# A change to a kernel

A Trainium2 kernel in Tile. Each change is traced through the code before it is run; then its result is given, and at the end why.

## The inputs

From the reference program:

~~~python
kernel_name = 'mk_perceiver_d2_seqx_r4_8e91da'
~~~

The reference program's inputs, by name, type and shape:

~~~text
x: float32 [32, 64, 256]
ctx_1024: float32 [32, 1601, 256]
mask_BxS2_ik0: int32 [32, 1601]
L0_xattn_wq: float32 [256, 256]
L0_xattn_bq: float32 [256]
L0_xattn_wk: float32 [256, 256]
L0_xattn_bk: float32 [256]
L0_xattn_wv: float32 [256, 256]
L0_xattn_bv: float32 [256]
L0_xattn_wo: float32 [256, 256]
L0_xattn_bo: float32 [256]
L0_attn_basis_q: float32 [32, 256]
L0_attn_phase_q: float32 [256, 32]
L0_attn_amp_q: float32 [256, 32]
L0_attn_basis_k: float32 [32, 256]
L0_attn_phase_k: float32 [256, 32]
L0_attn_amp_k: float32 [256, 32]
L0_attn_basis_v: float32 [32, 256]
L0_attn_phase_v: float32 [256, 32]
L0_attn_amp_v: float32 [256, 32]
L0_attn_basis_o: float32 [32, 256]
L0_attn_phase_o: float32 [256, 32]
L0_attn_amp_o: float32 [256, 32]
L0_ffn_Wg: float32 [256, 1]
L0_ffn_Wq: float32 [256, 256]
L0_ffn_Wk: float32 [256, 256]
L0_ffn_Wv: float32 [256, 256]
L0_ffn_Wo: float32 [256, 256]
L1_xattn_q_w: float32 [256, 256]
L1_xattn_q_b: float32 [256]
L1_xattn_k_w: float32 [256, 256]
L1_xattn_k_b: float32 [256]
L1_xattn_v_w: float32 [256, 256]
L1_xattn_v_b: float32 [256]
L1_attn_ln_gamma: float32 [256]
L1_attn_ln_beta: float32 [256]
L1_attn_w_qkv: float32 [256, 3072]
L1_attn_w_out: float32 [1024, 256]
L1_attn_log_temp: float32 [1]
L1_ffn_Wq: float32 [256, 512]
L1_ffn_bq: float32 [512]
L1_ffn_bn_gamma: float32 [64]
L1_ffn_bn_beta: float32 [64]
L1_ffn_sub_key0: float32 [32, 32]
L1_ffn_sub_key1: float32 [32, 32]
L1_ffn_expert_down: float32 [256, 256]
L1_ffn_expert_up: float32 [256, 256]
~~~

## The kernel

This version passes the check below. Parts that the changes do not touch are left out, as marked.

~~~python
import math
from contextlib import ExitStack
import concourse.bass as bass
import concourse.tile as tile
from concourse import bass_isa, mybir
from concourse._compat import with_exitstack
from concourse.masks import make_identity
F32 = mybir.dt.float32
F32R = mybir.dt.float32r
BF16 = mybir.dt.bfloat16
I32 = mybir.dt.int32
AF = mybir.ActivationFunctionType
ALU = mybir.AluOpType
AX = mybir.AxisListType
PSUM = bass.MemoryType.PSUM
DRAM = bass.MemoryType.DRAM
P = 128
NB, NQ, D = 32, 64, 256
NT = NB * NQ // P
# ... lines 20 to 26 left out
KG = 3 * P
# ... lines 28 to 31 left out
INNER = 1024
MAGIC = 12582912.0
NEG = -1.0e30
class Kernel:
    def __init__(self, ctx, tc, ins, out):
        self.tc, self.nc, self.ins, self.out = tc, tc.nc, ins, out
        self.flip = 0
        nc = self.nc
        self.const = ctx.enter_context(tc.tile_pool(name="const", bufs=1))
        self.X = self.const.tile([P, NT, D], F32, tag="X", name="X")
# ... lines 42 to 45 left out
        self.mhalf = self.const.tile([P, NT], F32, tag="mhalf", name="mhalf")
        nc.gpsimd.memset(self.mhalf, -0.5)
        self.sc = ctx.enter_context(tc.tile_pool(name="sa1_sc", bufs=1))
        keep = ctx.enter_context(tc.tile_pool(name="keep", bufs=1, space=DRAM))
        self.hd = keep.tile([P, NT, D], F32, tag="hd", name="hd")
        self.wid = keep.tile([2, P, 3 * INNER], BF16, tag="wid", name="wid")
        self.wod = keep.tile([P, 8, D], BF16, tag="wod", name="wod")
        self.mh = self.const.tile([P, NT], F32, tag="mh", name="mh")
    def evac(self, dst, src):
        self.flip ^= 1
        if self.flip:
            self.nc.scalar.copy(dst, src)
        else:
            self.nc.vector.tensor_copy(dst, src)
    def load_natural(self, dst, src):
        self.nc.sync.dma_start(dst, src.rearrange("(n p) m -> p n m", p=P))
    def load_cols(self, pool, src, n, name):
        t = pool.tile([P, n], F32, tag=name, name=name)
        with self.nc.allow_non_contiguous_dma(reason="a bias, once"):
            self.nc.sync.dma_start(t, src.rearrange("(n p) -> p n", p=P))
        return t
    def load_row(self, pool, src, n, name):
        t = pool.tile([P, n], F32, tag=name, name=name)
        self.nc.sync.dma_start(t, src.unsqueeze(0).to_broadcast([P, n]))
        return t
    def load_weight(self, pool, name):
        w = pool.tile([P, 2, D], F32, tag=name, name=name)
        self.load_natural(w, self.ins[name])
        return w
    def load_weight_T(self, pool, ps, name):
        raw = pool.tile([P, 2, D], F32, tag="wraw", name=f"raw_{name}", bufs=2)
        self.load_natural(raw, self.ins[name])
# ... lines 78 to 86 left out
    def inv_sqrt(self, pool, var, eps, name):
        nc = self.nc
        shape = list(var.shape)
        v = pool.tile(shape, F32, tag="isq_v", name=f"{name}_v")
        y = pool.tile(shape, F32, tag="isq_y", name=f"{name}_y")
        t = pool.tile(shape, F32, tag="isq_t", name=f"{name}_t")
# ... lines 93 to 100 left out
    def norm_stats(self, pool, src, name):
        nc = self.nc
        st = pool.tile([P, NT, 6], F32, tag="ln_st", name=f"{name}_st")
        mv = pool.tile([P, NT, 2], F32, tag="ln_mv", name=f"{name}_mv")
        for t in range(NT):
            nc.vector.bn_stats(st[:, t, :], src[:, t, :])
            nc.vector.bn_aggr(mv[:, t, :], st[:, t, :])
        return mv, self.inv_sqrt(pool, mv[:, :, 1], 1e-5, name)
    def layernorm_T(self, pool, ps, dst, name):
        nc = self.nc
        mv, rstd = self.norm_stats(pool, self.X, name)
        for g in range(4):
            xn = pool.tile([P, 4, D], F32, tag="ln_xn", name=f"{name}_xn{g}", bufs=2)
            for i in range(4):
                t = 4 * g + i
                nc.vector.tensor_scalar(
                    xn[:, i, :], self.X[:, t, :], mv[:, t, 0:1], rstd[:, t : t + 1],
                    ALU.subtract, ALU.mult,
                )
            for cc in range(2):
# ... lines 121 to 125 left out
                self.evac(dst[:, cc, g * 512 : (g + 1) * 512], tp)
    def project(self, ps, w, xT, col, n, name):
        t = ps.tile([P, 512], F32, tag="mm", name=name)
        for cc in range(2):
            self.nc.tensor.matmul(
                t[:, :n], w[:, cc, col : col + P], xT[:, cc, :], start=(cc == 0), stop=(cc == 1)
            )
        return t
    def rsqrt(self, pool, var, eps, name):
        nc = self.nc
        shape = list(var.shape)
        v = pool.tile(shape, F32, tag="rq_v", name=f"{name}_v")
        y = pool.tile(shape, F32, tag="rq_y", name=f"{name}_y")
        t = pool.tile(shape, F32, tag="rq_t", name=f"{name}_t")
        nc.gpsimd.tensor_scalar(v, var, eps, None, ALU.add)
        nc.gpsimd.tensor_tensor(y, v, self.mhalf[:, : shape[1]], ALU.pow)
# ... lines 142 to 146 left out
    def split_fp32r(self, pool, src, name, tag):
        nc = self.nc
        hi = pool.tile(list(src.shape), F32R, tag=f"{tag}_hi", name=f"{name}_hi")
        lo = pool.tile(list(src.shape), F32R, tag=f"{tag}_lo", name=f"{name}_lo")
        nc.vector.tensor_copy(hi, src)
        nc.vector.tensor_tensor(lo, src, hi.bitcast(F32), ALU.subtract)
        return hi, lo
    def cosine(self, pool, dst, ph, name, tags):
        nc = self.nc
        shape = list(ph.shape)
# ... lines 157 to 159 left out
        n = pool.tile(shape, F32, tag=tags[0], name=f"{name}_n")
        r = pool.tile(shape, F32, tag=tags[1], name=f"{name}_r")
# ... lines 162 to 168 left out
        nc.scalar.activation(dst, r, AF.Sin)
# ... lines 170 to 173 left out
    def load_x(self, t, n):
        xin = self.ins["x"].rearrange("b q d -> (b q) d").rearrange("(t p) d -> p t d", p=P)
        self.nc.sync.dma_start(self.X[:, t : t + n, :], xin[:, t : t + n, :])
    def biases(self, wp, n, which):
        b = self.WNAMES[n][3]
        got = []
        for x in which:
            full = self.ins[b % x if n else b + x]
            if x == "v":
                got.append(self.load_row(wp, full, D, f"b{x}{n}"))
            else:
                got.append(self.load_cols(wp, full, 2, f"b{x}{n}"))
        return got
    def stream_setup(self, wp, bg, bank):
        nc, ins = self.nc, self.ins
        self.wo = self.load_weight(wp, "L0_xattn_wo")
        self.bo = self.load_row(wp, ins["L0_xattn_bo"], D, "bo0")
# ... lines 191 to 196 left out
        ph = bg.tile([P, 2, 4 * NH], F32, tag="kz", name="ph")
        am = bg.tile([P, 2, 4 * NH], F32, tag="pT", name="am")
        bas = bg.tile([P, D], F32, tag="kT", name="bas")
        for i, x in enumerate("qkvo"):
            sl = slice(i * NH, (i + 1) * NH)
            self.load_natural(ph[:, :, sl], ins[f"L0_attn_phase_{x}"])
            self.load_natural(am[:, :, sl], ins[f"L0_attn_amp_{x}"])
            nc.sync.dma_start(bas[sl], ins[f"L0_attn_basis_{x}"])
            yield
        self.wff = [self.load_weight(wp, f"L0_ffn_W{x}") for x in "qkvo"]
        self.wg = self.load_cols(wp, ins["L0_ffn_Wg"].rearrange("n o -> (n o)"), 2, "wg")
        self.own = wp.tile([P, 8], F32, tag="own", name="own")
        nc.vector.tensor_reduce(
            self.own, self.ident.rearrange("p (h d) -> p h d", d=16), AX.X, ALU.add
# ... lines 211 to 258 left out
        for c0 in (0, half):
            n = min(half, NK - c0)
            mi = bg.tile([NB, half], I32, tag="kz", name=f"mi{c0}")
            nc.sync.dma_start(mi[:, :n], ins["mask_BxS2_ik0"][:, c0 : c0 + n])
            yield
            yield
            mf = bg.tile([NB, half], BF16, tag="pT", name=f"mf{c0}")
            nc.vector.tensor_scalar(mf[:, :n], mi[:, :n], 0.0, NEG, ALU.is_gt, ALU.mult)
            nc.sync.dma_start(self.rows[:, 0, c0 : c0 + n], mf[:, :n])
        yield
    def temperature(self):
        nc, sc = self.nc, self.sc
        lt = sc.tile([P, 1], F32, tag="lt", name="sa1_lt")
        nc.sync.dma_start(lt, self.ins["L1_attn_log_temp"].unsqueeze(0).to_broadcast([P, 1]))
        yield
        yield
        temp = self.exact_exp(sc, lt, "sa1_ex")
        yield
        tr = sc.tile([P, 1], F32, tag="tr", name="sa1_tr")
        tg = sc.tile([P, 1], F32, tag="tg", name="sa1_tg")
        nc.vector.tensor_scalar(temp, temp, 4096.0, None, ALU.mult)
        nc.vector.tensor_scalar(tr, temp, MAGIC, None, ALU.add)
        nc.vector.tensor_scalar(tr, tr, MAGIC, None, ALU.subtract)
        nc.vector.tensor_tensor(tg, tr, temp, ALU.is_gt)
        nc.vector.tensor_tensor(tr, tr, tg, ALU.subtract)
        nc.vector.tensor_scalar(temp, tr, 1.0 / 4096.0, None, ALU.mult)
        self.temp = temp
        yield
    def affine_grids(self, bg):
        nc = self.nc
        self.gb = []
        for i, x in enumerate(("gamma", "beta")):
            row = self.wo[:, i, :]
            nc.sync.dma_start(
                row, self.ins[f"L1_attn_ln_{x}"].unsqueeze(0).to_broadcast([P, D])
            )
            yield
            yield
            m = self.sc.tile([P, 1], F32, tag="gb_m", name=f"sa1_{x}_m")
# ... lines 298 to 304 stand in the diff
            self.gb.append(row)
            yield
# ... lines 307 to 314 stand in the diff
                self.ins[which][i * P : (i + 2) * P, :].rearrange("(n p) m -> p n m", p=P),
                self.wod[:, i : i + 2, :],
# ... lines 317 to 332 stand in the diff
    def weight_grid(self, which, got):
        m = self.all_max(self.sc, got, f"{which}_am")
# ... lines 335 to 349 stand in the diff
            nc.sync.dma_start(dst, r)
# ... lines 351 to 357 stand in the diff
            mv = small.tile([P, 2, 2], F32, tag="mv", name=f"{name}_mv")
            nc.vector.bn_stats(st[:, 0, :], src)
            nc.vector.bn_aggr(mv[:, 0, :], st[:, 0, :])
            rstd = self.rsqrt(small, mv[:, 0:1, 1], 1e-5, name)
            yield
            nc.vector.tensor_scalar(h, src, mv[:, 0, 0:1], rstd, ALU.subtract, ALU.mult)
        nc.gpsimd.tensor_tensor(h, h, self.gb[0], ALU.mult)
        nc.gpsimd.tensor_tensor(h, h, self.gb[1], ALU.add)
        yield
        yield
        nc.vector.tensor_reduce(
            self.mh[:, t : t + 1], h, AX.X, ALU.max, apply_absolute_value=True
        )
        nc.sync.dma_start(self.hd[:, t, :], h)
        yield
    def stream(self):
        nc, tc, ins = self.nc, self.tc, self.ins
        with ExitStack() as ctx:
            def pool(tag, bufs=1, **kw):
                return ctx.enter_context(tc.tile_pool(name=f"st_{tag}", bufs=bufs, **kw))
            wp = pool("wp")
            dram = pool("dram", space=DRAM)
            inp = pool("in", 2)
            kq = pool("kq", 2)
            kp_ = pool("kst", 3)
            vp_ = pool("v", 2)
            pt = pool("pt", 3)
            small = pool("s", 4)
            work = pool("w", 2)
            bg = pool("bg", 1)
# ... lines 388 to 404 left out
            def normed(g, name):
                x = self.X[:, 2 * g : 2 * g + 2, :]
                st = small.tile([P, 2, 6], F32, tag="st", name=f"{name}_st{g}")
                mv = small.tile([P, 2, 2], F32, tag="mv", name=f"{name}_mv{g}")
# ... lines 409 to 411 left out
                rstd = self.rsqrt(small, mv[:, :, 1], 1e-5, f"{name}_rs{g}")
# ... lines 413 to 427 left out
                xT = bg.tile([P, 2, 2 * P], F32, tag="xT", name=f"{name}_xT{g}")
                nc.scalar.copy(xT, tp.rearrange("p (c n) -> p c n", c=2))
                yield
                return xT
            def project(dst, w, xT, name):
                t = bank(name).rearrange("p (c n) -> p c n", c=2)
                for oc in range(2):
                    for cc in range(2):
                        nc.tensor.matmul(
                            t[:, oc, :], w[:, cc, oc * P : (oc + 1) * P], xT[:, cc, :],
# ... lines 438 to 441 left out
            def queries(n, g):
                name = f"xa{n}"
                if g == 0 and n == 1:
                    self.load_natural(self.wq, ins[self.WNAMES[n][0]])
                xT = yield from normed(g, name)
                qp = project(None, self.wq, xT, f"{name}_qp{g}")
# ... lines 448 to 466 left out
                for s, part in enumerate(QPARTS):
                    nc.sync.dma_start(
                        q[16 * s : 16 * s + 16], qd[part].rearrange("(h d) n -> d h n", d=16)
                    )
                if n == 1:
                    nc.gpsimd.memset(q[96:97], 1.0)
                qsts[NG * n + g] = q
                yield
            def heads_out(raw, name, f=""):
                tp = bank(f"{name}_ot").rearrange("p (h d) -> p h d", d=32)
                for q4 in range(4):
                    nc.tensor.transpose(
                        tp[:, 4 * q4 : 4 * q4 + 4, :].rearrange("p h d -> p (h d)"),
                        raw[:, 2 * q4 : 2 * q4 + 2, :].rearrange("p b q -> p (b q)"), self.ident,
                    )
                rs = small.tile([P, 16], F32, tag="rs", name=f"{name}_rc")
                nc.vector.reciprocal(rs, tp[:, :, 16])
                o = bg.tile([P, 16, 16], F32, tag=f + "o", name=f"{name}_o")
                nc.vector.tensor_tensor(
                    o, tp[:, :, :16], rs.unsqueeze(2).to_broadcast([P, 16, 16]), ALU.mult
                )
                yield
                return o.rearrange("p h d -> p (h d)")
            def flipped(o, name, f=""):
                tp = bank(f"{name}_oT").rearrange("p (c n) -> p c n", n=P)
                for c in range(2):
                    nc.tensor.transpose(tp[:, c, :], o[:, c * P : (c + 1) * P], self.ident)
                oT = bg.tile([P, 2, P], F32, tag=f + "oT", name=f"{name}_oTs")
                nc.scalar.copy(oT, tp[:, :2, :])
                yield
                return oT
            def finish(n, t):
# ... lines 499 to 504 stand in the diff
                x = self.X[:, t, :]
                if n == 1:
                    nc.vector.tensor_tensor(x, x, o, ALU.add)
                    return
                yield
                oT = yield from flipped(o, name, "f")
                ao = bank(f"{name}_ao")
                for c in range(2):
                    nc.tensor.matmul(
                        ao[:, :D], oT[:, c, :], self.wo[:, c, :], start=(c == 0), stop=(c == 1)
                    )
                nc.vector.tensor_tensor(o, ao[:, :D], self.bo, ALU.add)
                nc.vector.tensor_tensor(x, x, o, ALU.add)
                yield
            def attention(g, name, qT, kT, mask, out):
                def own_keys(t, c):
                    kz = bg.tile([P, 2, 8, NQ], F32, tag="kz", name=f"{name}_kz{g}_{t}_{c}")
                    for b in range(2):
                        nc.gpsimd.tensor_tensor(
                            kz[:, b],
                            kT[:, c, (2 * t + b) * NQ : (2 * t + b + 1) * NQ]
                            .unsqueeze(1).to_broadcast([P, 8, NQ]),
                            self.own.unsqueeze(2).to_broadcast([P, 8, NQ]), ALU.mult,
                        )
                        yield
                    return kz
                for t in range(2):
                    e = bg.tile([P, 2, 8, NQ], F32, tag="e", name=f"{name}_e{g}_{t}")
                    kz = yield from own_keys(t, 0)
                    for c in range(2):
                        sp = bank(f"{name}_s{g}_{t}_{c}").rearrange("p (h k) -> p h k", k=NQ)
                        if mask is not None:
                            nc.tensor.matmul(
                                sp, self.blkb,
# ... lines 539 to 541 left out
                        for b in range(2):
                            n = 2 * t + b
                            nc.tensor.matmul(
                                sp[64 * b : 64 * b + 64], qT[:, c, n * NQ : (n + 1) * NQ],
                                kz[:, b].rearrange("p h k -> p (h k)"),
                                start=mask is None, stop=True,
                            )
                        mx = small.tile([P, 8], F32, tag="mx8", name=f"{name}_mx{g}_{t}_{c}")
                        nc.vector.tensor_reduce(mx, sp, AX.X, ALU.max)
                        nc.vector.tensor_tensor(
                            e[:, c], sp, mx.unsqueeze(2).to_broadcast([P, 8, NQ]), ALU.subtract
# ... lines 553 to 555 left out
                        if c == 0:
                            kz = yield from own_keys(t, 1)
                    yield
                    pT = bg.tile([P, 8, P], F32, tag="pT", name=f"{name}_pT{g}_{t}")
                    for c in range(2):
# ... lines 561 to 567 left out
                        nc.scalar.copy(pT[:, 4 * c : 4 * c + 4, :], tp)
                        yield
                    av = bank(f"{name}_av{g}_{t}").rearrange("p (s q) -> p s q", q=NQ)
                    for b in range(2):
                        for q4 in range(4):
                            for hh in range(4):
                                p, j = (4 * q4 + hh) // 2, hh % 2
                                r = slice(64 * j, 64 * j + 64)
                                nc.tensor.matmul(
                                    av[32 * hh : 32 * hh + 32, 2 * q4 + b, :],
                                    self.v2[r, 2 * t + b, p, :],
                                    pT[r, p, 64 * b : 64 * b + 64], start=True, stop=True,
                                )
                    raw = bg.tile([P, 8, NQ], F32, tag="kz", name=f"{name}_raw{g}_{t}")
                    nc.scalar.copy(raw, av)
                    yield
                    o = yield from heads_out(raw, f"{name}_{g}_{t}")
                    oT = yield from flipped(o, f"{name}_{g}_{t}")
                    yield from out(t, oT)
            def values(g, name, xT, w, cols):
                vp = bank(f"{name}_v{g}").rearrange("p (b n) -> p b n", n=P)
                nc_ = len(w)
                for b in range(4):
                    for j in range(2):
                        for cc in range(nc_):
                            nc.tensor.matmul(
                                vp[64 * j : 64 * j + 64, b, :],
                                xT[cc][:, b * NQ : (b + 1) * NQ],
# ... lines 596 to 601 left out
            def self0(g):
                xT = yield from normed(g, "sa0")
                rp = bank(f"sa0_rp{g}")
                for cc in range(2):
                    nc.tensor.matmul(
                        rp[: 3 * NH, : 2 * P], self.basT[:, cc, : 3 * NH], xT[:, cc, :],
# ... lines 608 to 632 left out
                def out(t, oT):
# ... lines 634 to 644 left out
                    x = self.X[:, 2 * g + t, :]
                    nc.vector.tensor_tensor(x, x, ao[:, :D], ALU.add)
                    yield
                yield from attention(g, "sa0", qT, kT, None, out)
            def ffn0(g):
                xT = yield from normed(g, "ff0")
                zp = bank(f"ff0_z{g}")
                for t in range(2):
                    for cc in range(2):
                        nc.tensor.matmul(
                            zp[:, t : t + 1], xT[:, cc, t * P : (t + 1) * P],
                            self.wg[:, cc : cc + 1], start=(cc == 0), stop=(cc == 1),
                        )
                def two(tag):
                    return small.tile([P, 2], F32, tag=f"ff_{tag}", name=f"ff0_{tag}{g}")
# ... lines 660 to 684 left out
                nc.vector.tensor_reduce(own, dg, AX.X, ALU.add)
# ... lines 686 to 692 left out
                nc.vector.tensor_reduce(rank, row, AX.X, ALU.add)
# ... lines 694 to 703 left out
                qp = project(None, self.wff[0], xT, f"ff0_qp{g}")
# ... lines 705 to 707 left out
                kp = project(None, self.wff[1], xT, f"ff0_kp{g}")
# ... lines 709 to 712 left out
                values(g, "ff0", [xT[:, 0, :], xT[:, 1, :]], [wv[:, 0, :], wv[:, 1, :]], None)
                yield
                def out(t, oT):
# ... lines 716 to 721 left out
                    x = self.X[:, 2 * g + t, :]
# ... lines 723 to 726 left out
                yield from attention(g, "ff0", qT, kT, mask, out)
            def load(b, g):
                c0, n = KEYGROUPS[g]
                raw = inp.tile([P, 2, KG], F32, tag="raw", name=f"raw{b}_{g}")
                nc.sync.dma_start(
                    raw[:, :, : n * P],
                    ins["ctx_1024"][b % NB, :, c0 * P : (c0 + n) * P].rearrange(
# ... lines 734 to 737 left out
            def split(b, g, raw):
                n = KEYGROUPS[g][1] * P
                hi = inp.tile([P, 2, KG], F32R, tag="chi", name=f"chi{b}_{g}")
                lo = inp.tile([P, 2, KG], F32R, tag="clo", name=f"clo{b}_{g}")
                nc.vector.tensor_copy(hi[:, :, :n], raw[:, :, :n])
                nc.gpsimd.tensor_tensor(
                    lo[:, :, :n], raw[:, :, :n], hi[:, :, :n].bitcast(F32), ALU.subtract
                )
                return hi, lo
            kds, vs, ksts = {}, {}, {}
            seq = [(b, g) for b in range(2 * NB) for g in range(len(KEYGROUPS))]
            def weight(n, x):
                raw = inp.tile([P, 2, D], F32, tag="raw", name=f"wraw{n}_{x}")
                self.load_natural(raw, ins[self.WNAMES[n][x]])
# ... lines 752 to 754 left out
            def projections():
                parts = {0: split(*seq[0], raws.pop(0))}
                wk = cut(wraw.pop(), 0, 1)
                wv = None
                raws[1] = load(*seq[1])
                wraw.append(weight(0, 2))
                for i, (b, g) in enumerate(seq):
# ... lines 762 to 764 left out
                    if b % NB == 0 and g == 0:
                        parts[i + 1] = split(*seq[i + 1], raws.pop(i + 1))
                        if b == 0:
                            wv = cut(wraw.pop(), 0, 2)
# ... lines 769 to 781 left out
                    if i + 1 < len(seq) and i + 1 in raws:
                        parts[i + 1] = split(*seq[i + 1], raws.pop(i + 1))
                    hi, lo = parts.pop(i)
# ... lines 785 to 787 left out
                    for oc in range(2):
# ... lines 789 to 791 left out
                        for cc in range(2):
                            for w, x in ((0, hi), (0, lo), (1, hi)):
# ... lines 794 to 814 left out
                    for i0 in range(0, n, 2):
                        two = min(2, n - i0)
                        vp = ps_m.tile([P, 2, D], F32, tag="mm", name=f"vp{b}_{g}_{i0}")
                        for i1 in range(two):
                            o = slice((i0 + i1) * P, (i0 + i1 + 1) * P)
                            j = 0
                            for cc in range(2):
                                for x, w in ((hi, 0), (hi, 1), (lo, 0)):
# ... lines 823 to 835 left out
            def fetch(u):
# ... lines 837 to 839 left out
                for s, part in enumerate(PARTS):
# ... lines 841 to 854 left out
            def maxima(u):
# ... lines 856 to 858 left out
                mx = small.tile([P, 2, 4], F32, tag="mx", name=f"mx{u}")
                for p in range(2):
                    for g, (k0, n) in enumerate(NATGROUPS):
                        sp = ps_n.tile([P, 512], F32, tag="sp", name=f"sp{u}_{p}_{g}")
                        for j in range(2):
                            nc.tensor.matmul(
                                sp[64 * j : 64 * j + 64, :n], q[:NR, h0 + 2 * p + j, tok],
                                k[:NR, 2 * p + j, k0 : k0 + n], start=True, stop=True,
                            )
                        nc.vector.tensor_reduce(mx[:, p, g : g + 1], sp[:, :n], AX.X, ALU.max)
                        yield
                neg = small.tile([P, 2], F32, tag="neg", name=f"neg{u}")
                mm = small.tile([P, 2, 3], BF16, tag="mm", name=f"mm{u}")
                nc.gpsimd.memset(mm[:, :, 0:1], 1.0)
                nc.vector.tensor_reduce(neg, mx, AX.X, ALU.max, negate=True)
# ... lines 874 to 887 left out
            def probabilities(u, i):
# ... lines 889 to 891 left out
                two = min(2, NCH - 2 * i)
                m = min(P, NK - 2 * i * P)
                sp = ps_t.tile([P, 2, 4, NQ], F32, tag="tp", name=f"tp{u}_{i}")
                for c in range(two):
                    k0 = (2 * i + c) * P
                    for h in range(4):
                        nc.tensor.matmul(
                            sp[:m, c, h, :], k[:NA, h, k0 : k0 + m], q[:NA, h0 + h, tok],
                            start=True, stop=True,
                        )
                e = pt.tile([P, 2, 4, NQ], F32, tag="e", name=f"e{u}_{i}")
                nc.scalar.activation(e[:m, :two], sp[:m, :two], AF.Exp)
                return e
            def weighted(u, i, e):
                b, q4 = divmod(u, 4)
                slot = 2 * q4 + b % 2
                v = vs[b]
                for c in range(2 * i, min(2 * i + 2, NCH)):
                    m = min(P, NK - c * P)
                    for h in range(4):
                        nc.tensor.matmul(
                            acc[32 * h : 32 * h + 17, slot, :], v[c][:m, 4 * q4 + h, :],
                            e[:m, c - 2 * i, h, :], start=(c == 0), stop=(c == NCH - 1),
                        )
            NU = 2 * NB * 4
            proj = projections()
            made = [0]
            def keys_values(target):
                while made[0] < target * PER_BATCH:
                    got = next(proj, None)
# ... lines 922 to 950 stand in the diff
                        groups.sort(key=lambda x: x[0])
                        current.append(groups.pop(0)[1])
                    if next(current[0], True) is None:
                        return
                    current.pop()
            raws = {0: load(*seq[0])}
            wraw = [weight(0, 1)]
            self.load_x(0, 2)
            self.wq = wp.tile([P, 2, D], F32, tag="wq", name="wq")
            self.load_natural(self.wq, ins[self.WNAMES[0][0]])
            self.bq, self.bk, self.bv = self.biases(wp, 0, "q"), self.biases(wp, 0, "k"), []
            ones = bg.tile([NB, NKP], BF16, tag="e", name="ones")
            nc.vector.memset(ones, 1.0)
            for i in range(2):
                nc.sync.dma_start(self.rows[:, 1 + i, :], ones)
            for t, n in ((2, 2), (4, 4), (8, 8)):
                self.load_x(t, n)
            steps = queries(0, 0)
            while made[0] < PER_BATCH:
                next(steps, None)
                made[0] += next(proj)
            for _ in steps:
                pass
            fetch(0)
            fetch(1)
            LEAD = 1.5
            keys_values(1.3)
            for _ in maxima(0):
                pass
            keys_values(LEAD)
            groups.append((15, self.stream_setup(wp, bg, bank)))
# ... lines 982 to 989 stand in the diff
                    fetch(u + 2)
                nat = maxima(u + 1) if u + 1 < NU else iter(())
                for i in range(4):
                    now = []
                    for j in range(2 * i, min(2 * i + 2, 7)):
                        if i < 3:
                            next(nat, None)
                        now.append((u, j, probabilities(u, j)))
                    for done in late:
                        weighted(*done)
                        if done[1] == 6 and done[0] % 8 == 7:
                            n, t = divmod(done[0] // 8, NT)
                            ends.append((n, t, finish(n, t)))
# ... lines 1003 to 1021 stand in the diff
        got = pool.tile([P, 1], F32, tag=name, name=name)
        nc.vector.tensor_reduce(part, cols, AX.X, ALU.max)
        nc.gpsimd.partition_all_reduce(got, part, P, bass_isa.ReduceOp.max)
        return got
    def grid(self, pool, m, name):
        nc = self.nc
        m2 = pool.tile([P, 1], F32, tag="gr_m", name=f"{name}_m")
        f = pool.tile([P, 1], F32, tag="gr_f", name=f"{name}_f")
        c = pool.tile([P, 1], F32, tag="gr_c", name=f"{name}_c")
        s = pool.tile([P, 1], F32, tag=f"{name}_s", name=f"{name}_s")
        inv = pool.tile([P, 1], F32, tag=f"{name}_i", name=f"{name}_i")
        nc.vector.tensor_scalar(m2, m, 1e-8, None, ALU.max)
        nc.vector.tensor_scalar(f, m2, 1.0 / 127.0, None, ALU.mult)
        nc.vector.tensor_scalar(f.bitcast(I32), f.bitcast(I32), 0x7F800000, None, ALU.bitwise_and)
        nc.vector.tensor_scalar(s, f, 0.5, None, ALU.mult)
        for _ in range(3):
            nc.vector.tensor_scalar(c, s, 127.0, m2, ALU.mult, ALU.is_lt)
            nc.vector.scalar_tensor_tensor(s, c, 1.0, s, ALU.add, ALU.mult)
        nc.vector.reciprocal(inv, s)
        return s, inv
    def times(self, pool, a, b, name):
        t = pool.tile([P, 1], F32, tag=name, name=name)
        self.nc.vector.tensor_tensor(t, a, b, ALU.mult)
        return t
    def below(self, pool, k, name):
        c = pool.tile([P, 1], F32, tag=name, name=name)
        self.nc.vector.tensor_scalar(c, k, 1.0, 0.5, ALU.min, ALU.mult)
        self.nc.vector.tensor_scalar(c, c, -0.5, None, ALU.add)
        return c
    def floor_ints(self, pool, dst, x, k, c, name):
        nc = self.nc
        t = pool.tile(list(x.shape), F32, tag="fi_t", name=f"{name}_t")
        nc.scalar.activation(t, x, AF.Identity, bias=c, scale=k)
        nc.vector.tensor_scalar(dst, t, MAGIC, MAGIC, ALU.add, ALU.subtract)
    def floor_to(self, pool, dst, x, factor, name):
        nc = self.nc
        shape = list(x.shape)
        t = pool.tile(shape, F32, tag="fl_t", name=f"{name}_t")
        r = pool.tile(shape, BF16, tag="fl_r", name=f"{name}_r")
        g = pool.tile(shape, BF16, tag="fl_g", name=f"{name}_g")
# ... lines 1062 to 1064 left out
        nc.gpsimd.tensor_tensor(dst, r, g, ALU.subtract)
    def round_to(self, pool, dst, x, factor, name):
        nc = self.nc
        t = pool.tile(list(x.shape), F32, tag="rd_t", name=f"{name}_t", bufs=2)
        nc.vector.tensor_scalar(t, x, factor, MAGIC, ALU.mult, ALU.add)
        nc.vector.tensor_scalar(dst, t, MAGIC, 127.0, ALU.subtract, ALU.min)
    def exact_exp(self, pool, x, name):
        nc = self.nc
        n = pool.tile([P, 1], F32, tag="ex_n", name=f"{name}_n")
        r = pool.tile([P, 1], F32, tag="ex_r", name=f"{name}_r")
        p = pool.tile([P, 1], F32, tag="ex_p", name=f"{name}_p")
        e = pool.tile([P, 1], I32, tag="ex_e", name=f"{name}_e")
        hi = 0.693359375
        nc.vector.tensor_scalar(n, x, 1.0 / math.log(2.0), MAGIC, ALU.mult, ALU.add)
        nc.vector.tensor_scalar(n, n, MAGIC, None, ALU.subtract)
        nc.vector.scalar_tensor_tensor(r, n, -hi, x, ALU.mult, ALU.add)
        nc.vector.scalar_tensor_tensor(r, n, hi - math.log(2.0), r, ALU.mult, ALU.add)
# ... lines 1082 to 1087 left out
    def l1_self(self):
        nc, tc, ins = self.nc, self.tc, self.ins
        INNER = 1024
        with ExitStack() as ctx:
            sc = self.sc
            temp = self.temp
            keep = ctx.enter_context(tc.tile_pool(name="sa1_keep", bufs=1))
            wout = keep.tile([P, 8, D], BF16, tag="wout", name="sa1_wout")
            v2 = keep.tile([P, NB, 512], BF16, tag="v2", name="sa1_v2")
            rz = keep.tile([P, NT, 2, 8], F32, tag="rz", name="sa1_rz")
# ... lines 1098 to 1100 left out
            with ExitStack() as qk:
                with ExitStack() as hw:
                    hwp = hw.enter_context(tc.tile_pool(name="sa1_hw", bufs=1, side="right"))
                    hT = hwp.tile([P, 2, NTOK], BF16, tag="hT", name="sa1_hT")
                    wi = hwp.tile([P, 2, 3 * INNER], BF16, tag="wi", name="sa1_wi")
# ... lines 1106 to 1109 left out
                    fl = hw.enter_context(tc.tile_pool(name="sa1_fl", bufs=3, side="right"))
# ... lines 1111 to 1122 left out
                    for oc in range(24):
                        for g in range(2):
                            t = qkv_T(oc, g, f"sa1_m{oc}_{g}")
                            nc.vector.tensor_reduce(
                                mx[:, oc * 2 + g : oc * 2 + g + 1], t, AX.XY, ALU.max,
# ... lines 1128 to 1134 left out
                    for oc in range(16):
                        for g in range(2):
                            t = qkv_T(oc, g, f"sa1_q{oc}_{g}")
                            dst = (qT if oc < 8 else kT)[:, oc % 8, g * 1024 : (g + 1) * 1024]
                            self.floor_ints(
                                fl, dst.rearrange("p (i n) -> p i n", i=2), t, k1, c1,
                                f"sa1_fq{oc}_{g}",
                            )
                    for b2 in range(NB // 2):
                        t = ps.tile([P, 2, 512], F32, tag="mm", name=f"sa1_v{b2}")
                        for i in range(2):
                            n = (2 * b2 + i) * NQ
                            for cc in range(2):
                                for x in range(2):
                                    nc.tensor.matmul(
                                        t[64 * x : 64 * x + 64, i, :], hT[:, cc, n : n + NQ],
                                        wi[:, cc, 2 * INNER :].rearrange(
# ... lines 1152 to 1159 left out
                e = ep.tile([P, NT, 2, 8, NQ], F32, tag="e", name="sa1_e")
                fl = qk.enter_context(tc.tile_pool(name="sa1_fl2", bufs=2))
# ... lines 1162 to 1174 left out
                mx = sc.tile([P, NT], F32, tag="mxd", name="sa1_mxd")
                for t in range(NT):
                    d = dots(t, f"sa1_dm{t}")
                    nc.vector.tensor_reduce(
                        mx[:, t : t + 1], d.rearrange("p j a k -> p (j a k)"), AX.X, ALU.max,
# ... lines 1180 to 1186 left out
                for t in range(NT):
# ... lines 1188 to 1198 left out
                    nc.vector.tensor_reduce(top, f, AX.X, ALU.max)
# ... lines 1200 to 1203 left out
                    nc.vector.tensor_reduce(
                        rz[:, t].rearrange("p j a -> p (j a)"), et, AX.X, ALU.add
# ... lines 1206 to 1210 left out
            fl = ctx.enter_context(tc.tile_pool(name="sa1_fl3", bufs=2))
            mx = sc.tile([P, NT], F32, tag="mxo", name="sa1_mxo")
            with tc.tile_pool(name="sa1_pst", bufs=2, space=PSUM) as ps_t, tc.tile_pool(
                name="sa1_pso", bufs=2, space=PSUM
            ) as ps_o:
                for t in range(NT):
# ... lines 1217 to 1255 left out
                    nc.vector.tensor_reduce(
                        mx[:, t : t + 1], ox.rearrange("p x m n -> p (x m n)"), AX.X, ALU.max,
# ... lines 1258 to 1268 left out
            fop = ctx.enter_context(tc.tile_pool(name="sa1_fo", bufs=1))
            fo = fop.tile([P, NT, D], F32, tag="fo", name="sa1_fo")
            mf = sc.tile([P, NT // 2], F32, tag="mxf", name="sa1_mxf")
            with tc.tile_pool(name="sa1_psf", bufs=4, space=PSUM) as ps:
                for t2 in range(NT // 2):
# ... lines 1274 to 1288 left out
                    nc.vector.tensor_reduce(
                        mf[:, t2 : t2 + 1], fp, AX.XY, ALU.max, apply_absolute_value=True
                    )
                    nc.scalar.copy(fo[:, 2 * t2 : 2 * t2 + 2, :], fp)
# ... lines 1293 to 1296 left out
            for g in range(4):
                f = fl.tile([P, 4, D], BF16, tag="ff", name=f"sa1_ff{g}")
                self.floor_to(fl, f, fo[:, 4 * g : 4 * g + 4, :], k4, f"sa1_fl{g}")
                x = self.X[:, 4 * g : 4 * g + 4, :]
                nc.vector.scalar_tensor_tensor(x, f, s_f, x, ALU.mult, ALU.add)
    def l1_grids(self, sc, hT, wi, wout):
        nc, tc = self.nc, self.tc
        with ExitStack() as ctx:
            pool = ctx.enter_context(tc.tile_pool(name="sa1_g", bufs=1))
            fl = ctx.enter_context(tc.tile_pool(name="sa1_gf", bufs=2))
            ps = ctx.enter_context(tc.tile_pool(name="sa1_gps", bufs=4, space=PSUM))
            h = pool.tile([P, NT, D], F32, tag="h", name="sa1_h")
            for i in range(2):
                nc.sync.dma_start(wi[:, i, :], self.wid[i])
            for t, n in ((0, 8), (8, 7), (15, 1)):
                nc.sync.dma_start(h[:, t : t + n, :], self.hd[:, t : t + n, :])
            nc.sync.dma_start(wout, self.wod)
            s_h, i_h = self.grid(sc, self.all_max(sc, self.mh, "sa1_mhm"), "sa1_gh")
            for g in range(8):
                hi = fl.tile([P, 2, D], BF16, tag="hi", name=f"sa1_hi{g}")
                self.floor_to(fl, hi, h[:, 2 * g : 2 * g + 2, :], i_h, f"sa1_fh{g}")
                for cc in range(2):
                    tp = ps.tile([P, 2, P], BF16, tag="tpb", name=f"sa1_ht{g}_{cc}")
                    for i in range(2):
                        nc.tensor.transpose(
                            tp[:, i, :], hi[:, i, cc * P : (cc + 1) * P], self.identb
# ... lines 1323 to 1327 left out
        return s_h, self.wscale["L1_attn_w_qkv"][0], self.wscale["L1_attn_w_out"][0]
    def l1_ffn(self):
        nc, tc, ins = self.nc, self.tc, self.ins
        NE, NKEY, PAD = 256, 32, 36
        SENT, HIT = -1.0e30, 1.0e30
        with ExitStack() as ctx:
# ... lines 1334 to 1336 left out
            G = one.tile([P, NT, NE], F32, tag="G", name="pk_G")
# ... lines 1338 to 1340 left out
            self.load_natural(up, ins["L1_ffn_expert_up"])
            n2 = one.tile([P, NT, 16], F32, tag="n2", name="pk_n2")
            nc.vector.tensor_reduce(
                grp, self.ident.rearrange("p (g k) -> p g k", g=4), AX.X, ALU.add
# ... lines 1345 to 1347 left out
            ) as ps:
                wq = pool.tile([P, 2, 512], F32, tag="wq", name="pk_wq")
                self.load_natural(wq, ins["L1_ffn_Wq"])
                bq = self.load_cols(pool, ins["L1_ffn_bq"], 4, "pk_bq")
                gam = pool.tile([P, 1], F32, tag="gam", name="pk_gam")
                bet = pool.tile([P, 1], F32, tag="bet", name="pk_bet")
                for i in range(2):
                    h = slice(64 * i, 64 * i + 64)
                    nc.sync.dma_start(gam[h], ins["L1_ffn_bn_gamma"].unsqueeze(1))
                    nc.sync.dma_start(bet[h], ins["L1_ffn_bn_beta"].unsqueeze(1))
                sk = pool.tile([P, NKEY], F32, tag="sk", name="pk_sk")
                for i in range(4):
                    nc.sync.dma_start(sk[32 * i : 32 * i + 32], ins[f"L1_ffn_sub_key{i % 2}"])
# ... lines 1361 to 1363 left out
                nc.vector.tensor_reduce(kn, sq, AX.X, ALU.add)
# ... lines 1365 to 1396 left out
                nc.vector.tensor_reduce(t1, mv[:, :, 0], AX.X, ALU.add)
# ... lines 1398 to 1404 left out
                nc.vector.tensor_reduce(t1, dm, AX.X, ALU.add)
# ... lines 1406 to 1432 left out
                for t in range(NT):
# ... lines 1434 to 1441 left out
            ps_s = ctx.enter_context(tc.tile_pool(name="pk_pss", bufs=2, space=PSUM))
            ps_t = ctx.enter_context(tc.tile_pool(name="pk_pst", bufs=2, space=PSUM))
            ps_o = ctx.enter_context(tc.tile_pool(name="pk_pso", bufs=2, space=PSUM))
            outv = self.out.rearrange("b q d -> (b q) d").rearrange("(t p) d -> t p d", p=P)
            for t in range(NT):
                sp = ps_s.tile([P, 16, NKEY], F32, tag="sp", name=f"pk_sp{t}")
                for c in range(4):
                    nc.tensor.matmul(
                        sp[:, 4 * c : 4 * c + 4, :].rearrange("p g k -> p (g k)"),
# ... lines 1451 to 1454 left out
                nc.vector.tensor_tensor(
                    s[:, :, :NKEY], sp, n2[:, t, :].unsqueeze(2).to_broadcast([P, 16, NKEY]),
# ... lines 1457 to 1471 left out
                nc.vector.tensor_reduce(z, w, AX.X, ALU.add)
# ... lines 1473 to 1483 left out
                nc.vector.tensor_reduce(
                    we, pr.rearrange("p h i k -> p (i k) h"), AX.X, ALU.add
                )
                rest = work.tile([P, 1], F32, tag="rest", name=f"pk_rest{t}")
                nc.vector.tensor_reduce(
                    rest, w.rearrange("p (h s) k -> p h s k", s=2)[:, :, 0, 8:], AX.XY, ALU.add
# ... lines 1490 to 1503 left out
                nc.vector.tensor_tensor(y, op[:, :D], self.X[:, t, :], ALU.add)
# ... lines 1505 to 1510 left out
def kernel_body(ctx: ExitStack, tc: tile.TileContext, ins: dict, out: bass.AP):
    Kernel(ctx, tc, ins, out).run()
def kernel(**inputs):
    import numpy as np
    import concourse.bacc as bacc
    from concourse.bass_utils import run_bass_kernel_spmd
    nc = bacc.Bacc("TRN2", target_bir_lowering=False, num_devices=1)
    arrays, ins = {}, {}
    for name, value in inputs.items():
# ... lines 1520 to 1522 left out
        elif name in ("L1_xattn_q_w", "L1_xattn_k_w", "L1_xattn_v_w"):
# ... lines 1524 to 1526 left out
        ins[name] = nc.dram_tensor(
            f"in_{name}_dram", a.shape, mybir.dt.from_np(a.dtype), kind="ExternalInput"
        ).ap()
    out = nc.dram_tensor("out_0_dram", (NB, NQ, D), F32, kind="ExternalOutput").ap()
    with tile.TileContext(nc) as tc:
        kernel_body(tc, ins, out)
    r = run_bass_kernel_spmd(nc, [arrays], core_ids=[0])
    return r.results[0]["out_0_dram"]
~~~

## The check

Each version is built for the chip and then run in the instruction-level simulator with its race detector on. The run must end, and the outputs must be finite and agree with the reference within bounds. A version can fail by a data race, a semaphore race, a deadlock, NaN or inf, wrong values, a read of memory that it has not written, or a refusal by the build. The simulator fills memory that was never written with NaN and refuses most reads of bytes that still belong to an earlier tile. Tile gives a tile its slot at its first write; tiles of one tag take their slots in the order in which the code first writes them, while other ready work may be reordered; a deadlock over slots is found when the kernel is built. The race detector takes semaphore waits and drains, with what follows from them, as order. Queue order serves between TensorE's matmuls and transposes, except in the row-tile case below; on another engine it does not order a compute instruction's write after an earlier compute instruction's read, whatever the distance. It also counts as data races, when nothing orders them, two engines on one PSUM bank and 32-partition quadrant, reads included; two matmuls from different row tiles of one tiling mode into one bank and quadrant; and two Pool instructions in which different Q7 cores both read or both write the same 16 partitions, the cores being counted from each operand's start partition. A wait on an engine's compute instruction covers its earlier compute instructions. Most reads of SBUF or PSUM bytes last written under another tensor's name are refused, padding included.

## Change 1, to the kernel above

~~~diff
--- before.py
+++ after.py
@@ -298,7 +298,7 @@
             nc.vector.tensor_reduce(m, row, AX.X, ALU.max, apply_absolute_value=True)
             s, inv = self.grid(self.sc, m, "sa1_gb")
             yield
-            t = bg.tile([P, D], F32, tag="xT", name=f"sa1_{x}_t")
+            t = bg.tile([P, D], F32, tag="fo", name=f"sa1_{x}_t")
             nc.vector.tensor_scalar(t, row, inv, MAGIC, ALU.mult, ALU.add)
             nc.vector.tensor_scalar(t, t, MAGIC, 127.0, ALU.subtract, ALU.min)
             nc.vector.tensor_scalar(row, t, s, None, ALU.mult)
@@ -307,8 +307,8 @@
     def weight_pieces(self, which):
         if which == "L1_attn_w_qkv":
             return [
-                (self.ins[which][i * P : (i + 1) * P, c : c + 768], self.wid[i, :, c : c + 768])
-                for i in range(2) for c in range(0, 3 * INNER, 768)
+                (self.ins[which][i * P : (i + 1) * P, c : c + 512], self.wid[i, :, c : c + 512])
+                for i in range(2) for c in range(0, 3 * INNER, 512)
             ]
         return [
             (
@@ -317,16 +317,16 @@
             )
             for i in range(0, 8, 2)
         ]
-    def weight_max(self, bg, which, lo, hi, got):
-        nc = self.nc
-        for i, (src, _) in enumerate(self.weight_pieces(which)[lo:hi]):
+    def weight_max(self, bg, which, got):
+        nc = self.nc
+        for i, (src, _) in enumerate(self.weight_pieces(which)):
             shape = [P] + list(src.shape)[1:]
-            w = bg.tile(shape, F32, tag=("kz", "pT")[i % 2], name=f"{which}_a{lo + i}")
+            w = bg.tile(shape, F32, tag="fraw", name=f"{which}_a{i}")
             nc.sync.dma_start(w, src)
             yield
             yield
             nc.vector.tensor_reduce(
-                got[:, lo + i : lo + i + 1], w, AX.XY if len(shape) == 3 else AX.X, ALU.max,
+                got[:, i : i + 1], w, AX.XY if len(shape) == 3 else AX.X, ALU.max,
                 apply_absolute_value=True,
             )
         yield
@@ -335,15 +335,15 @@
         yield
         self.wscale[which] = self.grid(self.sc, m, f"{which}_g")
         yield
-    def weight_round(self, bg, which, lo, hi):
-        nc = self.nc
-        for i, (src, dst) in enumerate(self.weight_pieces(which)[lo:hi]):
+    def weight_round(self, bg, which):
+        nc = self.nc
+        for i, (src, dst) in enumerate(self.weight_pieces(which)):
             shape = [P] + list(src.shape)[1:]
-            w = bg.tile(shape, F32, tag=("kz", "pT")[i % 2], name=f"{which}_b{lo + i}")
+            w = bg.tile(shape, F32, tag="fraw", name=f"{which}_b{i}")
             nc.sync.dma_start(w, src)
             yield
             yield
-            r = bg.tile(shape, BF16, tag="e", name=f"{which}_r{lo + i}")
+            r = bg.tile(shape, BF16, tag="fo", name=f"{which}_r{i}")
             nc.gpsimd.tensor_scalar(w, w, self.wscale[which][1], MAGIC, ALU.mult, ALU.add)
             yield
             nc.vector.tensor_scalar(r, w, MAGIC, 127.0, ALU.subtract, ALU.min)
@@ -351,7 +351,7 @@
         yield
     def twice_normed(self, small, bg, t):
         nc = self.nc
-        h = bg.tile([P, D], F32, tag="pT", name=f"sa1_h{t}")
+        h = bg.tile([P, D], F32, tag="foT", name=f"sa1_h{t}")
         for i, src in enumerate((self.X[:, t, :], h)):
             name = f"sa1_n{i}_{t}"
             st = small.tile([P, 2, 6], F32, tag="st", name=f"{name}_st")
@@ -499,6 +499,7 @@
                 name = f"xa{n}_{t}"
                 raw = bg.tile([P, 8, NQ], F32, tag="fraw", name=f"{name}_raw")
                 nc.scalar.copy(raw, acc)
+                yield
                 yield
                 o = yield from heads_out(raw, name, "f")
                 nc.vector.tensor_tensor(o, o, self.bv[n], ALU.add)
@@ -922,29 +923,28 @@
                     if got is None:
                         return
                     made[0] += got
-            ends, groups, current = [], [], []
-            def finish_step():
-                while ends:
-                    n, t, steps = ends[0]
-                    if next(steps, True) is None:
-                        return
-                    ends.pop(0)
-                    if n == 1:
-                        groups.append((NU, self.twice_normed(small, bg, t)))
-                    elif t % 2 == 1:
-                        g = t // 2
-                        groups.append((128 + 16 * g - 2, self0(g)))
-                        groups.append((128 + 16 * g - 1, ffn0(g)))
+            ends, spare, groups, current = [], [], [], []
             def prepare():
-                for which, n in (("L1_attn_w_qkv", 8), ("L1_attn_w_out", 4)):
+                yield from self.affine_grids(bg)
+                for which, n in (("L1_attn_w_qkv", 12), ("L1_attn_w_out", 4)):
                     got = self.sc.tile([P, n], F32, tag=f"wm{n}", name=f"{which}_m")
-                    for i in range(0, n, 4):
-                        groups.append((NU - 60, self.weight_max(bg, which, i, i + 4, got)))
-                    groups.append((NU - 59, self.weight_grid(which, got)))
-                    for i in range(0, n, 4):
-                        groups.append((NU - 58, self.weight_round(bg, which, i, i + 4)))
-                groups.append((NU - 80, self.affine_grids(bg)))
-                groups.append((NU - 50, self.temperature()))
+                    yield from self.weight_max(bg, which, got)
+                    yield from self.weight_grid(which, got)
+                    yield from self.weight_round(bg, which)
+                yield from self.temperature()
+            def end_step():
+                for queue in (ends, spare):
+                    while queue:
+                        n, t, steps = queue[0]
+                        if next(steps, True) is None:
+                            return
+                        queue.pop(0)
+                        if n == 1:
+                            spare.append((2, t, self.twice_normed(small, bg, t)))
+                        elif n == 0 and t % 2 == 1:
+                            g = t // 2
+                            groups.append((128 + 16 * g - 2, self0(g)))
+                            groups.append((128 + 16 * g - 1, ffn0(g)))
             def group_step():
                 while current or groups:
                     if not current:
@@ -982,8 +982,8 @@
             late = []
             for u in range(NU):
                 b, q4 = divmod(u, 4)
-                if u == 140:
-                    prepare()
+                if u == 132:
+                    spare.append((2, 0, prepare()))
                 if u % 16 == 1 and u + 15 < NU:
                     groups.append((u + 15, queries(*divmod((u + 15) // 16, NG))))
                 if 2 <= u + 2 < NU and u + 2 not in ksts:
@@ -1003,19 +1003,17 @@
                             next(ends[-1][2])
                     late = now
                     next(nat, None)
-                    if ends:
-                        finish_step()
-                    else:
-                        group_step()
+                    group_step()
                     keys_values(LEAD + (4 * u + i + 1) / 16.0)
+                    end_step()
                 for _ in nat:
                     pass
             for done in late:
                 weighted(*done)
-            for _ in finish(1, NT - 1):
-                pass
-            for _ in self.twice_normed(small, bg, NT - 1):
-                pass
+            ends.append((1, NT - 1, finish(1, NT - 1)))
+            while ends or spare:
+                end_step()
+            assert not groups and not current
     def all_max(self, pool, cols, name):
         nc = self.nc
         part = pool.tile([P, 1], F32, tag="am_part", name=f"{name}_part")
~~~

### Trace

**Step 1. Inventory, in diff order.**
- `affine_grids`: grid scratch `t` moves from tag "xT" to "fo" in `bg`.
- `weight_pieces`: QKV columns go from 768 to 512 per piece, 8 pieces to 12.
- `weight_max`: no lo/hi; `w` goes from "kz"/"pT" to "fraw"; maxima are written at `got[:, i]`.
- `weight_round`: `w` to "fraw", `r` from "e" to "fo".
- `twice_normed`: `h` from "pT" to "foT".
- `finish`: one more `yield` after the copy of `acc` to `raw` ("fraw").
- Scheduling: `finish_step` is replaced by `end_step` over `ends` then `spare`; `prepare` is now a generator.
- Main loop: `prepare()` enters `spare` at u=132 instead of 140; each i runs `group_step`, `keys_values`, `end_step`.
- Tail: the last `finish` is queued, both lists are drained, and an assert is added.

**Step 2. Shapes and bytes.** 12 × 512 = 6144 = 2 × 3072, so `wid` is fully covered. `w` is [P,512] F32, 2048 B per partition; `raw` [P,8,64] F32 is also 2048 B. The output pieces [P,2,256] F32 are 2048 B. `r` [P,512] BF16 is 1024 B, as is `o` [P,16,16] F32. `h` [P,256] F32 equals `oT` [P,2,128] at 1024 B. No tag of `bg` grows. `got` is [P,12] under tag "wm12" with columns 0..11 all written before `all_max`. Nothing is left unwritten here.

**Step 3. Operands.** `weight_round` keeps its Pool op on SBUF `w` and its Vector op from SBUF `w` to SBUF `r`. The memories and dtypes are those of the earlier lines; only tags and width differ. No PSUM operand reaches Pool.

**Step 4. Who can interrupt whom?** `bg = pool("bg", 1)`, so each tag has one slot. The old code kept the grid work inside `groups`, where `current` is run to its end before another group starts; its tags "kz", "pT", "e", "xT" belonged to that serial list. The tags "fraw", "fo", "foT" belonged to `finish` alone. Now `spare` generators share them with `finish`. In `end_step`, `for queue in (ends, spare)` steps `ends` first and returns on its first yield, so a suspended `prepare` stays suspended until the whole `finish` is traced. The question is which slots `prepare` holds at such a suspension.

**Step 5. Counting the yields of `prepare`.** `affine_grids` has 4 yields per grid: two after the load, one after `grid`, one at the end. That is yields 1..8. `weight_max` for QKV has 2 × 12 + 1 = 25, yields 9..33. `weight_grid` gives 34 and 35. `weight_round` has 3 per piece: piece q yields at 36+3q, 37+3q (load issued) and 38+3q (after the Pool op). Its last yield, outside the loop, is number 72.

**Step 6. First trips.** NU = 2·32·4 = 256. The `finish` of n=0, t=15 is created at u=128, i=0, and its few steps end before u=132. From u=132 to 135 there are 16 `end_step` calls, so `prepare` stands at yield 16 = 8+2·3+2: piece 3 of `weight_max` is loaded in "fraw" and not yet reduced.

At u=136, i=0, done[0]=135 creates `finish(1,0)`. Its `raw` wants "fraw" and must follow `w3`. The only remaining access of `w3` is the Vector reduce into `got`, which needs neither `raw` nor `o`. Other ready work may be reordered, so that reduce can be placed ahead and `raw` gets the slot. Delay only.

**Step 7. Middle trip.** `finish(1,0)` takes the calls at u=136, i=0 and i=1; the call at i=2 ends it and falls through to `spare`. From i=2 of u=136 to i=3 of u=143 there are 30 calls, bringing `prepare` to yield 46. With 36+3·3=45, that is the second yield of piece 3 of `weight_round`: `nc.sync.dma_start(w, src)` for `b3` is traced, and the Pool op and the write of `r3` are not.

At u=144, i=0, done[0]=143 gives n=1, t=1. `finish(1,1)` is created and stepped:
- `nc.scalar.copy(raw, acc)` first-writes a "fraw" tile after `b3`.
- `heads_out(raw, name, "f")` transposes `raw` and writes `o` with tag `f + "o"` = "fo".
- `ends` is emptied before `prepare` goes on, so all this precedes `r3` in code order.

Then `prepare` resumes: the Pool op on `b3`, a yield, and `nc.vector.tensor_scalar(r, w, ...)`, the first write of `r3` in "fo".

**Step 8. Does the cycle close?**
- `raw` needs the slot of `b3`, free only after the last access of `b3`, the Vector op writing `r3`.
- That op needs the "fo" slot. Tiles of one tag are first written in code order, so `o` comes before `r3` and must be released.
- `o` is computed from the transposes of `raw`.
Thus `raw` → `b3` released → `r3` written → `o` released → `raw`. With bufs=1 in both tags, no reordering of ready work breaks it, since every link is a data dependence or the order within a tag.

**Step 9. Is the count sensitive?** After the Vector op of one piece, the next piece's `w` is loaded before the next yield. Every yield of the loop therefore leaves a live `w` with its `r` unwritten. QKV rounding spans 36 calls between yields 36 and 71, while a `finish` comes every 32 calls. An error of several yields at u=144 still lands inside the loop.

**Step 10. Remaining places.** `h` in "foT" does not meet `flipped`, since n=1 returns before it and n=0 is over. `self.wo` rows are overwritten after the last n=0 use in code order, which Tile tracks. The assert is not checked here; it matters only after the cycle.

**Step 11. Weighing.** The slot cycle between "fraw" and "fo" at u=144 is certain on every schedule and would be found while the kernel is built. No earlier race or unwritten read appears. The forecast is a deadlock.

Verdict before the run: it deadlocks (chance of passing: 4 in 100).

### Result

The version deadlocked.

~~~text
DeadlockException: Deadlock detected!
Tile xa1_0_raw_36925 (needed by I-36926, InstTensorCopy from kernel.py::501) is waiting for a slot of tag 'fraw' of pool 'st_bg' (bufs=1); all of that tag's slots are held by L1_attn_w_qkv_a3_36831.
If the tiles on a line above must be live at the same time, raise bufs= for their tag or give some of them another tag.
  line 1529, in kernel: with tile.TileContext(nc) as tc:
~~~

## Trying a fix

The message names raw of finish(1, 0) as waiting for the one 'fraw' slot, held by a3 of weight_max. Step 6 places that meeting at u=136 rightly: 16 calls after u=132 leave prepare after a3's load, before its tensor_reduce. Its conclusion is wrong: the build did not get past the copy at line 501 by taking the reduce, which the code writes later. The new tag "fraw" in weight_max, held over two yields, set this off. weight_round makes the same slip with w over three yields, and its r in "fo" adds the cycle of step 8. A repair must let no suspended spare generator hold a slot that finish needs. Moving the yields ahead of each load does so without more SBUF; delaying finish would keep acc occupied.

~~~diff
--- before.py
+++ after.py
@@ -322,8 +322,8 @@
         for i, (src, _) in enumerate(self.weight_pieces(which)):
             shape = [P] + list(src.shape)[1:]
+            yield
+            yield
             w = bg.tile(shape, F32, tag="fraw", name=f"{which}_a{i}")
             nc.sync.dma_start(w, src)
-            yield
-            yield
             nc.vector.tensor_reduce(
                 got[:, i : i + 1], w, AX.XY if len(shape) == 3 else AX.X, ALU.max,
@@ -340,11 +340,11 @@
         for i, (src, dst) in enumerate(self.weight_pieces(which)):
             shape = [P] + list(src.shape)[1:]
+            yield
+            yield
+            yield
             w = bg.tile(shape, F32, tag="fraw", name=f"{which}_b{i}")
             nc.sync.dma_start(w, src)
-            yield
-            yield
             r = bg.tile(shape, BF16, tag="fo", name=f"{which}_r{i}")
             nc.gpsimd.tensor_scalar(w, w, self.wscale[which][1], MAGIC, ALU.mult, ALU.add)
-            yield
             nc.vector.tensor_scalar(r, w, MAGIC, 127.0, ALU.subtract, ALU.min)
             nc.sync.dma_start(dst, r)
~~~

Each weight piece now takes and finishes its "fraw" and "fo" tiles between two yields, so finish meets only tiles whose last access is already traced. The number of yields and the space stay as they were. The h tile in "foT" still spans yields, but finish with n=1 never takes that tag. What remains is a possible second fault in the small tags shared by twice_normed and the groups, or in group_step and the final assert. Chance of passing: 82 in 100.

The patched version passed the check.

The pass confirms that with no weight tile of "fraw" or "fo" live across a yield, the build ends. It does not show why the reduce was not taken first; the `weight_round` hunk was not tested alone, and the patched version was not run on a chip. The patch cures the fault. It gives up the yields between load and use, and so the other work traced there.

## Why change 1 failed

The rule is the check's: a tile takes its slot at its first write, and tiles of one tag are first written in code order. A generator suspended with a live tile therefore puts that tile's last reader, in code order, behind whatever another generator writes first under the tag meanwhile.

The message does not say what kept the ready reduce from being placed. Likely it was the order in which the instructions were offered, with the reduce behind Vector work of `finish` that waits for `raw`.

Before the change, the weight tiles used "kz", "pT" and "e" inside groups run to their end, apart from the "fraw" and "fo" of `finish`.

On a chip. The build stops while the instructions are being ordered, so no program exists and nothing reaches a chip.

The trace in hindsight. The outcome was reached at a later meeting of the same two generators than the one reported. Steps 4 and 5 decided it: shared one-slot tags and a `prepare` suspended mid-piece, with a recount that holds.

Step 6 is false where it ends in "Delay only." The build stopped at that meeting. Its ground, that the reduce "can be placed ahead", rested on a guess about the builder.

Step 11 therefore misplaces the stop with "at u=144"; it is u=136. The b3 cycle of steps 7 and 8 recounts correctly (30 calls, yield 46) and follows from the printed rules, but no run reached it. The patched version lacks it, since `w` and `r` of `weight_round` are no longer live at any yield.

To carry over. When generators that interleave are given a shared tag with bufs=1, check at each yield whether one still holds a tile whose last reader is traced after the other's first write. Do not dismiss such a meeting as a delay because the reader looks ready.
